# A change to a kernel

A Trainium2 kernel in raw Bass. Each change is traced through the code before it is run; then its result is given, and at the end why.

## The inputs

From the reference program:

~~~python
kernel_name = 'mk_metaformer_d1_conv_nchw256_r4_f57372'
_drawn_inputs = setup_inputs
def setup_inputs(seed: int=0):
    np.random.seed(seed)
    _w = jnp.asarray
    def _rec_inputs():
        import jax
        import jax.numpy as jnp
        _gk = jax.random.key(seed)
        x = -7.109e-05 + 0.9999 * jax.random.normal(jax.random.fold_in(_gk, 1), (16, 64, 32, 32), jnp.float32)
        return x
    x = _rec_inputs()
    def _L0_conv_setup():
        import jax, jax.numpy as jnp
        import numpy as np
        B, C, H, W_ = (16, 64, 32, 32)
        key = jax.random.key(seed)
        k1, k2 = jax.random.split(key)
        x = jax.random.normal(k1, (B, C, H, W_), dtype=jnp.float32)
        Wm = jax.random.normal(k2, (C, C), dtype=jnp.float32) * (1.0 / np.sqrt(C))
        b = jnp.zeros((C,), dtype=jnp.float32)
        return {'x': x, 'W': Wm, 'b': b}
    _L0_conv_all = _L0_conv_setup()
    _L0_conv_in = {k: v for k, v in _L0_conv_all.items() if k in ('W', 'b')}
    del _L0_conv_all
    def _L0_ffn_setup():
        import math
        import jax, jax.numpy as jnp
        import numpy as np
        CAPACITY_FACTOR = 1.25
        key = jax.random.key(seed)
        ks = jax.random.split(key, 5)
        B, L, D, F, E = (8, 2048, 64, 256, 8)
        h = jax.random.normal(ks[0], (B, L, D), dtype=jnp.float32)
        gate_w = jax.random.normal(ks[1], (D, E), dtype=jnp.float32) * 0.02
        gate_b = jnp.zeros((E,), dtype=jnp.float32)
        w1 = jax.random.normal(ks[2], (E, D, F), dtype=jnp.float32) * (1.0 / math.sqrt(D))
        b1 = jnp.zeros((E, F), dtype=jnp.float32)
        w2 = jax.random.normal(ks[3], (E, F, D), dtype=jnp.float32) * (1.0 / math.sqrt(F))
        b2 = jnp.zeros((E, D), dtype=jnp.float32)
        return {'h': h, 'gate_w': gate_w, 'gate_b': gate_b, 'w1': w1, 'b1': b1, 'w2': w2, 'b2': b2}
    _L0_ffn_all = _L0_ffn_setup()
    _L0_ffn_in = {k: v for k, v in _L0_ffn_all.items() if k in ('gate_w', 'gate_b', 'w1', 'b1', 'w2', 'b2')}
    del _L0_ffn_all
    return {'x': x, 'L0_conv_W': _L0_conv_in['W'], 'L0_conv_b': _L0_conv_in['b'], 'L0_ffn_gate_w': _L0_ffn_in['gate_w'], 'L0_ffn_gate_b': _L0_ffn_in['gate_b'], 'L0_ffn_w1': _L0_ffn_in['w1'], 'L0_ffn_b1': _L0_ffn_in['b1'], 'L0_ffn_w2': _L0_ffn_in['w2'], 'L0_ffn_b2': _L0_ffn_in['b2']}
def setup_inputs(seed=0):
    import zlib
    import numpy as np
    out = dict(_drawn_inputs(seed))
    spreads = {'L0_conv_b': (0.0, 0.529),
     'L0_ffn_gate_b': (0.0, 0.1),
     'L0_ffn_b1': (0.0, 0.8),
     'L0_ffn_b2': (0.0, 0.8)}
    factors = {}
    for name, (base, spread) in spreads.items():
        noise = np.random.default_rng([zlib.crc32(name.encode()), seed]).standard_normal(out[name].shape)
        drawn = base * np.exp(spread * noise) if base else spread * noise
        out[name] = jnp.asarray(drawn.astype(out[name].dtype))
    for name, factor in factors.items():
        out[name] = (out[name] * factor).astype(out[name].dtype)
    return out
~~~

## The kernel

This version passes the check below. Parts that the changes do not touch are left out, as marked.

~~~python
import concourse.bass as bass
from concourse import mybir
from contextlib import ExitStack
NB, C, HW = 16, 64, 1024
P = 128
NG = NB // 2
TT = HW // P
S = 2 * TT
E, F = 8, 256
NTOK = NB * HW
CAP = -(-NTOK * 5 // (4 * E))
SLOTS = E * CAP
ROW = C + 2
ST = CAP // P
UT = 4
NU = ST // UT
YG = 4
SIDE = 32
SURE = 1
class Group:
    def __init__(self, loop, offset):
        self.g = 2 * loop + offset
        self.u = offset % 2
        self.half = loop + offset // 2
class Turn:
    def __init__(self, loop, offset, front=True, back=True, ahead=True):
        self.i = 2 * loop + offset
        self.front = Group(loop, offset) if front else None
        self.back = Group(loop, offset - 1) if back else None
        self.ahead = Group(loop, offset + 1) if ahead else None
def unit_at(k, local):
    k, local = k + local // (2 * NU), local % (2 * NU)
    return k, local, 2 * NU * k + local, 2 * k + local // NU, local // NU, local % NU, local % 2
def build(nc, x, conv_w, conv_b, gate_w, gate_b, w1, b1, w2, b2, const, dft, out):
    fp32, bf16, u32, i32 = mybir.dt.float32, mybir.dt.bfloat16, mybir.dt.uint32, mybir.dt.int32
    ALU, ACT, AX = mybir.AluOpType, mybir.ActivationFunctionType, mybir.AxisListType
    slot_rows = nc.dram_tensor("slot_rows", (SLOTS, ROW), fp32, kind="Internal").ap()
    token_out = nc.dram_tensor("token_out", (NTOK, C), fp32, kind="Internal").ap()
    x_rows = x.rearrange("b c h w -> (b c) (h w)")
    out_rows = out.rearrange("b c h w -> (b c) (h w)")
    with ExitStack() as ctx:
        def sb(name, shape, dt=fp32):
            return ctx.enter_context(nc.sbuf_tensor(name, shape, dt))
        def ps(name, shape):
            return ctx.enter_context(nc.psum_tensor(name, shape, fp32))
        def sem(name):
            return ctx.enter_context(nc.semaphore(name))
# ... lines 48 to 53 left out
        ident, centre, before, ones, dft_rows, own_q, scan_keep, e_less_8, token_of = views
# ... lines 55 to 74 left out
        sq1 = sb("sq1", [P, S, C])
        xn = sb("xn", [P, S, C])
        mix = sb("mix", [P, S, C])
        x1 = sb("x1", [P, S, C])
# ... lines 79 to 82 left out
        squares = [sb(f"squares{i}", [P, S]) for i in range(2)]
        variance = [sb(f"variance{i}", [P, S]) for i in range(2)]
        logvar = [sb(f"logvar{i}", [P, S]) for i in range(2)]
        root = [sb(f"root{i}", [P, S]) for i in range(2)]
        newton = [sb(f"newton{i}", [P, S]) for i in range(2)]
        rstd = [sb(f"rstd{i}", [P, S]) for i in range(2)]
        mean_n = sb("mean_n", [P, S])
        col = sb("col", [C, 2])
        colb = sb("colb", [C, 2, P])
        mean_q = sb("mean_q", [P, 4, S])
        row_freq = sb("row_freq", [4 * S, 2 * P])
        cf_exp = sb("cf_exp", [C, 2])
        cf_den = sb("cf_den", [C, 2])
# ... lines 96 to 104 left out
        den = sb("den", [P, S])
        pick = sb("pick", [P, S])
        hot = sb("hot", [P, 2, E, TT])
        run = sb("run", [P, 2, E, TT])
        counts_held = sb("counts_held", [P, E], i32)
        carry = sb("carry", [P, E])
        start = sb("start", [P, 2, E])
        place = sb("place", [P, 2, E, TT])
        own = sb("own", [P, 2, E, TT])
        rank = sb("rank", [P, S])
        slot_f = sb("slot_f", [P, S])
        over = sb("over", [P, S])
        token_f = sb("token_f", [P, S])
# ... lines 118 to 134 left out
        def flat(tile):
            return tile[:].rearrange("p s c -> p (s c)")[:, 0:HW]
        y_in = [x_in[0][:], x_in[1][:], flat(rows[0]), flat(rows[1])]
        o_sb = [flat(mix), flat(sq2), flat(x1), flat(xn)]
        psX = ps("psX", [P, HW])
        psC = ps("psC", [P, HW])
        psD = ps("psD", [P, HW])
        psT = ps("psT", [P, 512])
        psM = ps("psM", [P, 512])
        p_freq = psT[0:4 * S, 0:2 * P]
        p_col = psT[0:C, 256:258]
        p_z = psT[0:C, 258:260]
        p_cf = psT[:, 0:P]
        p_sf = psM[:, 0:C]
        p_log = psM[:, P:2 * P]
        p_base = psD[:, 512:512 + 2 * E]
        p_sum = psD[:, 512 + 2 * E:512 + 3 * E]
        centre_in = sem("centre_in")
        token_counted = sem("token_counted")
        const_in = sem("const_in")
        gw_zero = sem("gw_zero")
        warm_set = sem("warm_set")
        eps_set = sem("eps_set")
# ... lines 158 to 168 left out
        x_loaded = [sem(f"x_loaded{i}") for i in range(2)]
        x_centred = sem("x_centred")
        x_turned = sem("x_turned")
        squared1 = sem("squared1")
        squared2 = sem("squared2")
        xn_done = sem("xn_done")
        mean_done = sem("mean_done")
        col_mm = sem("col_mm")
        col_done = sem("col_done")
        freq_mm = sem("freq_mm")
        freq_done = sem("freq_done")
        cf_mm = sem("cf_mm")
        cf_exp_done = sem("cf_exp_done")
# ... lines 182 to 184 left out
        colb_done = sem("colb_done")
        cf_read = sem("cf_read")
        squares_summed = [sem(f"squares_summed{i}") for i in range(2)]
        log_done = [sem(f"log_done{i}") for i in range(2)]
        root_done = [sem(f"root_done{i}") for i in range(2)]
        mean_split = sem("mean_split")
        x1_done = sem("x1_done")
        x1_kept = sem("x1_kept")
        x1_turned = sem("x1_turned")
        x1T_done = sem("x1T_done")
        x1_centred = sem("x1_centred")
        logits_mm = sem("logits_mm")
        logits_read = sem("logits_read")
        below_done = sem("below_done")
        exp_done = sem("exp_done")
        numbered = sem("numbered")
        run_done = sem("run_done")
        base_mm = sem("base_mm")
        base_read = sem("base_read")
        rows_done = sem("rows_done")
        slots_done = sem("slots_done")
        rows_out = [sem(f"rows_out{i}") for i in range(2)]
        dve_step = sem("dve_step")
        first_slots = sem("first_slots")
        slot_loaded = [sem(f"slot_loaded{i}") for i in range(2)]
# ... lines 210 to 227 left out
        out_turned = sem("out_turned")
        out_added = sem("out_added")
        stored = [sem(f"stored{i}") for i in range(YG)]
        N_CONST = 2 * 16
        N_WEIGHTS = 6 * 16
        N_SETUP = 4
        FIRST_STEPS = 7
        TURN_STEPS = 25
        LAST_STEPS = 18
        SET_STEPS = 4
        A_STEPS = SET_STEPS + FIRST_STEPS + (NG - 1) * TURN_STEPS - 1 + LAST_STEPS
        def wait_past(engine, semaphore, value):
            if not isinstance(value, int) or value > 0:
                engine.wait_ge(semaphore, value)
        def each_turn(engine, body):
            body(Turn(0, 0, back=False))
            body(Turn(0, 1))
            body(Turn(0, 2))
            with engine.Fori(1, NG // 2 - 1) as k:
                for o in range(2):
                    body(Turn(k, 1 + o))
            body(Turn(0, NG - 1, ahead=False))
            body(Turn(0, NG, front=False, ahead=False))
        def each_pair(engine, body):
            body(0, False)
            with engine.Fori(1, E // 2 - 1) as k:
                body(k, False)
            body(E // 2 - 1, True)
        FIRST, OTHERS = slice(0, UT), slice(UT, ST)
        def each_out(engine, body):
            for b in range(YG):
                body(b, 0, b)
            with engine.Fori(1, NG // YG) as k:
                for b in range(YG):
                    body(YG * k + b, k, b)
# ... lines 263 to 280 left out
            def load_x(k, u):
                sp.wait_ge(x_turned, 2 * k + u + 1)
                sp.dma_start(x_in[u][:], x_rows[bass.ds((2 * k + u + 2) * P, P), :]).then_inc(x_loaded[u], 16)
# ... lines 284 to 293 left out
            def load_slots(k, u):
                sp.dma_start(slot_in[u][:], slot_rows[bass.ds((2 * k + u) * CAP, CAP), :]
                             .rearrange("(j p) c -> p j c", p=P)).then_inc(slot_loaded[u], 16)
            def load_weights(k, u):
                e = 2 * k + u
                for a in range(2):
                    sp.dma_start(w1_in[u][a * C:(a + 1) * C, :], w1[bass.ds(e, 1), :, :]
                                 .rearrange("a d f -> (a d) f")).then_inc(w_loaded[u], 16)
                sp.dma_start(w2_in[u][:], w2[bass.ds(e, 1), :, :]
                             .rearrange("a (h f) c -> f (a h) c", h=2)).then_inc(w_loaded[u], 16)
# ... lines 304 to 318 left out
            def load_y(g, u):
                sp.dma_start(y_in[u], token_out[bass.ds(g * S * P, S * P), :]
                             .rearrange("(p j) c -> p (j c)", p=P)).then_inc(y_loaded[u], 16)
# ... lines 322 to 333 left out
        def _(pool):
            nc.gpsimd.iota(token_i[:], pattern=[[1, S]], base=0, channel_multiplier=S).then_inc(token_counted, 1)
            pool.wait_ge(slot_init, E * 16)
            def start(work):
                pool.sem_inc(work, 1)
# ... lines 339 to 342 left out
            def dispatch(T):
                G = T.back
# ... lines 345 to 350 left out
                for s in range(S):
                    pool.indirect_dma_start(
                        out=slot_rows, out_offset=bass.IndirectOffsetOnAxis(ap=slots[G.u][:, s:s + 1], axis=0),
                        in_=rows[G.u][:, s, :], in_offset=None,
                        bounds_check=last_slot, oob_is_err=False).then_inc(rows_out[G.u], 16)
            each_turn(pool, dispatch)
            nc.gpsimd.memset(pool_mark[:], 0.0).then_inc(all_sent, 1)
# ... lines 358 to 362 left out
            def landed(b):
                pool.wait_ge(y_out[b], sent[b])
                pool.sem_inc(y_free, 1)
            def pair(k, last):
                for local in range(2 * NU):
# ... lines 368 to 371 left out
                    def scatter(i):
                        pool.indirect_dma_start(
                            out=token_out, out_offset=bass.IndirectOffsetOnAxis(ap=ids[:, UT * b + i, 1:2], axis=0),
                            in_=ys[b][:, i, :], in_offset=None,
                            bounds_check=last_token, oob_is_err=False).then_inc(y_out[b], 16)
                        if b >= SURE:
                            pool.reg_add(sent[b], sent[b], 16)
# ... lines 379 to 393 left out
        def _(act):
            act.dma_start(kc[:, 0:2 * P], const[:, 0:2 * P]).then_inc(centre_in, 16)
            act.preload_act_table_set("natural_log_exp_and_others")
            def square_ahead(G):
                act.wait_ge(x_centred, G.g + 1)
                wait_past(act, squares_summed[0], G.g)
                nc.scalar.activation(sq1[:].rearrange("p s c -> p (s c)"), psC[:], ACT.Square).then_inc(squared1, 1)
            def rough_root(G, norm):
                act.wait_ge(squares_summed[norm], G.g + 1)
                nc.scalar.activation(logvar[norm][:], squares[norm][:], ACT.Ln, bias=eps[norm][:, 0:1],
                                     scale=1.0 / C).then_inc(log_done[norm], 1)
                act.wait_ge(log_done[norm], G.g + 1)
                nc.scalar.activation(root[norm][:], logvar[norm][:], ACT.Exp, scale=-0.5).then_inc(root_done[norm], 1)
            def a_turn(T):
# ... lines 408 to 413 left out
                if T.front:
                    act.wait_ge(freq_mm, i + 1)
                    nc.scalar.copy(row_freq[:], p_freq).then_inc(freq_done, 1)
                    nc.scalar.activation(cf_exp[:], p_z, ACT.Exp, bias=ncb[:, 0:1], scale=-1.0).then_inc(cf_exp_done, 1)
                    act.wait_ge(cf_col_done, i + 1)
                    nc.scalar.copy(colb[:], cf_col[:].unsqueeze(2).to_broadcast([C, 2, P])).then_inc(colb_done, 1)
                if T.back:
                    act.wait_ge(below_done, i)
                    nc.scalar.activation(expo[:], below[:], ACT.Exp).then_inc(exp_done, 1)
                if T.ahead:
                    square_ahead(T.ahead)
                for half in range(2):
                    if T.front:
                        if half == 0:
                            wait_past(act, x1_kept, i)
                        act.wait_ge(x1_turned, 2 * i + half + 1)
                        nc.scalar.copy(x1T[:, 512 * half:512 * (half + 1)], psT[:]).then_inc(x1T_done, 1)
                    if T.ahead and half == 0:
                        rough_root(T.ahead, 0)
                if T.front:
                    act.wait_ge(x1T_done, 2 * i + 2)
                    nc.scalar.copy(x1T_all[:, bass.ds(i, 1), :].rearrange("p a n -> p (a n)"),
                                   x1T[:]).then_inc(x1_kept, 1)
                    for half in range(2):
                        act.wait_ge(x1_centred, 2 * i + half + 1)
                        wait_past(act, squares_summed[1], i)
                        nc.scalar.activation(sq2[:, 8 * half:8 * half + 8, :].rearrange("p s c -> p (s c)"),
                                             psD[:, 512 * half:512 * (half + 1)], ACT.Square).then_inc(squared2, 1)
            act.wait_ge(eps_set, 2)
            square_ahead(Group(0, 0))
            rough_root(Group(0, 0), 0)
            act.wait_ge(setup_mm, N_SETUP)
            nc.scalar.copy(cgw[:], psM[:, 0:2 * E]).then_inc(setup_done, 1)
            nc.scalar.copy(cwT[:], psM[0:C, 64:64 + C]).then_inc(setup_done, 1)
            nc.scalar.mul(ncb[:], psM[0:C, 128:129], -1.0).then_inc(setup_done, 1)
            nc.scalar.copy(b1_cols[:], psM[:, 256:256 + 2 * E]).then_inc(setup_done, 1)
            each_turn(act, a_turn)
            def flatten(k, u, cols=slice(0, ST)):
                if cols.stop == UT:
                    act.wait_ge(first_slots, 16)
                else:
                    act.wait_ge(slot_loaded[u], 16 * (k + 1))
                wait_past(act, slots_turned, (2 * k + u - 1) * NU)
                nc.scalar.copy(x_flat[u][:, C * cols.start:C * cols.stop].rearrange("p (j c) -> p j c", c=C),
                               slot_in[u][:, cols, 0:C]).then_inc(x_first_flat if cols.stop == UT else x_flat_done, 1)
            def take_turned(k, local):
                k, local, n, e, u, j, w = unit_at(k, local)
                act.wait_ge(slots_turned, n + 1)
                wait_past(act, hid_mm, n - 1)
                nc.scalar.copy(xT[w][:], (psT, psM)[w][:, 0:2 * P]).then_inc(xT_done, 1)
            def relu(k, local):
                k, local, n, e, u, j, w = unit_at(k, local)
                if j == 0:
                    act.wait_ge(b1_done, e + 1)
                act.wait_ge(hid_mm, n + 1)
                wait_past(act, y_mm, n - 1)
                for half in range(2):
                    last = nc.scalar.activation(
                        hid[w][:, half, :, :],
                        (psX, psC)[w][:].rearrange("p (a h n) -> p h a n", a=2, h=2)[:, half, :, :],
                        ACT.Relu, bias=b1_in[u][:, half:half + 1])
                last.then_inc(hid_done, 1)
            def take_y(k, local):
                k, local, n, e, u, j, w = unit_at(k, local)
                act.wait_ge(y_mm, n + 1)
                wait_past(act, y_turned, n - 1)
                nc.scalar.copy(yT[w][:], psD[:, 512 * w:512 * w + 2 * P]).then_inc(yT_done, 1)
            flatten(0, 0, FIRST)
            take_turned(0, 0)
# ... lines 483 to 501 left out
            def store(g, k, b):
                act.wait_ge(out_added, g + 1)
                act.dma_start(out_rows[bass.ds(g * P, P), :], o_sb[b]).then_inc(stored[b], 16)
            each_out(act, store)
        @block.vector
        def _(dve):
# ... lines 508 to 512 left out
            nc.vector.memset(empty_row[:], 1.0).then_inc(empty_set, 1)
            nc.vector.memset(carry[:], 0.0).then_inc(dve_step, 1)
            dve.wait_ge(weights_in, N_WEIGHTS)
            nc.vector.tensor_copy(gb[:], gb8[:].unsqueeze(1).unsqueeze(3)
                                  .to_broadcast([P, 2, E, TT])).then_inc(dve_step, 1)
            dve.wait_ge(centre_in, 16)
            dve.wait_ge(const_in, N_CONST)
# ... lines 520 to 523 left out
            class Steps:
                def __init__(self, base):
                    self.base, self.n = base, 0
                def done(self, instruction):
                    instruction.then_inc(dve_step, 1)
                    self.n += 1
                    return self.n
                def wait(self, n):
                    dve.wait_ge(dve_step, self.base + n)
            def sum_squares(st, i, norm, eps_value):
                nc.vector.tensor_reduce(squares[norm][:], (sq1, sq2)[norm][:], AX.X, ALU.add).then_inc(
                    squares_summed[norm], 1)
                dve.wait_ge(squares_summed[norm], i + 1)
                return st.done(nc.vector.tensor_scalar(variance[norm][:], squares[norm][:], 1.0 / C, eps_value,
                                                       ALU.mult, ALU.add))
            def newton_step(st, i, norm):
                y, q = root[norm][:], newton[norm][:]
                dve.wait_ge(root_done[norm], i + 1)
                st.wait(st.done(nc.vector.tensor_tensor(q, y, y, ALU.mult)))
                st.wait(st.done(nc.vector.scalar_tensor_tensor(q, q, -0.5, variance[norm][:], ALU.mult, ALU.mult)))
                st.wait(st.done(nc.vector.scalar_tensor_tensor(rstd[norm][:], q, 1.5, y, ALU.add, ALU.mult)))
            def over_c(tile):
                return tile.unsqueeze(2).to_broadcast([P, S, C])
            def thc(tile):
                return tile.rearrange("p (t h) c -> p t h c", h=2)
            def ht_e(tile):
                return tile[:].rearrange("p h e t -> p h t e")
            def th(tile):
                return tile[:].rearrange("p (t h) -> p h t", h=2)
            def over_e(tile):
                return th(tile).unsqueeze(2).to_broadcast([P, 2, E, TT])
            def a_turn(T):
                if isinstance(T.i, int) and T.i == 0:
                    st = Steps(SET_STEPS)
                else:
                    st = Steps(SET_STEPS + FIRST_STEPS + TURN_STEPS * (T.i - 1) - (0 if T.front else 1))
                i = T.i
                u = T.back.u if T.back else None
                def normalise():
                    newton_step(st, i, 0)
                    nc.vector.tensor_tensor(xn[:], psC[:].rearrange("p (s c) -> p s c", c=C), over_c(rstd[0][:]),
                                            ALU.mult).then_inc(xn_done, 1)
                    dve.wait_ge(xn_done, i + 1)
                    nc.vector.tensor_reduce(mean_n[:], xn[:], AX.X, ALU.add).then_inc(mean_done, 1)
                    dve.wait_ge(mean_done, i + 1)
                    nc.vector.tensor_tensor(mean_q[:], mean_n[:].unsqueeze(1).to_broadcast([P, 4, S]),
                                            own_q.unsqueeze(2).to_broadcast([P, 4, S]),
                                            ALU.mult).then_inc(mean_split, 1)
                def choose():
                    dve.wait_ge(squared2, 2 * i)
                    sum_squares(st, i - 1, 1, 1e-5)
                    newton_step(st, i - 1, 1)
                    wait_past(dve, rows_out[u], T.back.half * S * 16)
                    nc.vector.tensor_tensor(rows[u][:, :, 0:C], psD[:].rearrange("p (s c) -> p s c", c=C),
                                            over_c(rstd[1][:]), ALU.mult).then_inc(rows_done, 1)
                    dve.wait_ge(logits_mm, i)
                    nc.vector.tensor_tensor(
                        lg[:].rearrange("p h e t -> p t h e"), p_log.rearrange("p (t h e) -> p t h e", t=TT, h=2),
                        rstd[1][:].rearrange("p (t h) -> p t h", h=2).unsqueeze(3).to_broadcast([P, TT, 2, E]),
                        ALU.mult).then_inc(logits_read, 1)
                    nc.vector.tensor_copy(rows[u][:].bitcast(u32)[:, :, C + 1], token_f[:]).then_inc(numbered, 1)
                    dve.wait_ge(logits_read, i)
                    st.wait(st.done(nc.vector.tensor_tensor(lgb[:], lg[:], gb[:], ALU.add)))
                    st.wait(st.done(nc.vector.tensor_reduce(th(top), ht_e(lgb), AX.X, ALU.max)))
                    nc.vector.tensor_tensor(below[:], lgb[:], over_e(top), ALU.subtract).then_inc(below_done, 1)
                def gate():
                    dve.wait_ge(cf_exp_done, i + 1)
                    st.wait(st.done(nc.vector.tensor_scalar(cf_den[:], cf_exp[:], 1.0, None, ALU.add)))
                    nc.vector.reciprocal(cf_col[:], cf_den[:]).then_inc(cf_col_done, 1)
                def number():
                    dve.wait_ge(numbered, i)
                    st.done(nc.vector.tensor_scalar(token_f[:], token_f[:], float(S * P), None, ALU.add))
                    dve.wait_ge(below_done, i)
                    st.wait(st.done(nc.vector.scalar_tensor_tensor(
                        cand[:].rearrange("p h e t -> p (h e t)"), below[:].rearrange("p h e t -> p (h e t)"), 0.0,
                        e_less_8, ALU.is_equal, ALU.mult)))
                    st.wait(st.done(nc.vector.tensor_reduce(th(pick), ht_e(cand), AX.X, ALU.min)))
                    st.wait(st.done(nc.vector.tensor_tensor(hot[:], cand[:], over_e(pick), ALU.is_equal)))
                    nc.vector.tensor_tensor_scan(run[:].rearrange("p h e t -> p (h e t)"), scan_keep,
                                                 hot[:].rearrange("p h e t -> p (h e t)"), 0.0,
                                                 ALU.mult, ALU.add).then_inc(run_done, 1)
                    dve.wait_ge(exp_done, i)
                    st.wait(st.done(nc.vector.tensor_reduce(th(den), ht_e(expo), AX.X, ALU.add)))
                    st.done(nc.vector.reciprocal(rows[u][:, :, C], den[:]))
                def mix_in():
                    dve.wait_ge(sf_mm, i + 1)
                    nc.vector.tensor_tensor(
                        sf_all[:], p_sf.rearrange("p (h q t) -> p h q t", h=2, q=4),
                        own_q.unsqueeze(1).unsqueeze(3).to_broadcast([P, 2, 4, TT]), ALU.mult).then_inc(sf_read, 1)
                    dve.wait_ge(sf_read, i + 1)
                    st.wait(st.done(nc.vector.tensor_reduce(th(sf), sf_all[:].rearrange("p h q t -> p h t q"),
                                                            AX.X, ALU.add)))
                    dve.wait_ge(cf_mm, i + 1)
                    nc.vector.tensor_tensor(
                        thc(mix[:]), p_cf.rearrange("p (h c) -> p h c", h=2).unsqueeze(1).to_broadcast([P, TT, 2, C]),
                        thc(over_c(sf[:])), ALU.add).then_inc(cf_read, 1)
                    dve.wait_ge(cf_read, i + 1)
                    st.wait(st.done(nc.vector.tensor_tensor(mix[:], mix[:], xn[:], ALU.mult)))
                    dve.wait_ge(x_turned, i + 1)
                    wait_past(dve, x1_turned, 2 * i)
                    nc.vector.tensor_tensor(x1[:], mix[:], psX[:].rearrange("p (s c) -> p s c", c=C),
                                            ALU.add).then_inc(x1_done, 1)
                def square_next():
                    dve.wait_ge(squared1, i + 2)
                    sum_squares(st, i + 1, 0, 1e-6)
                def place_rows():
                    dve.wait_ge(base_mm, i)
                    st.wait(st.done(nc.vector.tensor_tensor(
                        start[:], p_base.rearrange("p (h e) -> p h e", h=2),
                        carry[:].unsqueeze(1).to_broadcast([P, 2, E]), ALU.add)))
                    nc.vector.tensor_tensor(carry[:], carry[:], p_sum, ALU.add).then_inc(base_read, 1)
                    st.wait(st.done(nc.vector.tensor_tensor(
                        place[:], run[:], start[:].unsqueeze(3).to_broadcast([P, 2, E, TT]), ALU.add)))
                    st.wait(st.done(nc.vector.tensor_tensor(own[:], place[:], hot[:], ALU.mult)))
                    st.wait(st.done(nc.vector.tensor_reduce(th(rank), ht_e(own), AX.X, ALU.add)))
                    st.done(nc.vector.scalar_tensor_tensor(slot_f[:], pick[:], float(CAP), rank[:], ALU.mult, ALU.add))
                    st.wait(st.done(nc.vector.tensor_scalar(over[:], rank[:], float(CAP), float(1 << 20),
                                                            ALU.is_gt, ALU.mult)))
                    nc.vector.scalar_tensor_tensor(slots[u][:], slot_f[:], float(E * CAP - 1), over[:], ALU.add,
                                                   ALU.add).then_inc(slots_done, 1)
                first = isinstance(i, int) and i in (1, 2)
                if T.front:
                    normalise()
# ... lines 647 to 654 left out
                if T.front:
                    mix_in()
                if T.ahead:
                    square_next()
                if T.back and not first:
                    place_rows()
                assert st.n == (FIRST_STEPS if not T.back else LAST_STEPS if not T.front else
                                TURN_STEPS if T.ahead else TURN_STEPS - 1)
            st = Steps(SET_STEPS - 1)
            dve.wait_ge(squared1, 1)
            st.wait(sum_squares(st, 0, 0, 1e-6))
            each_turn(dve, a_turn)
            nc.vector.tensor_copy(counts_held[:], carry[:]).then_inc(counts_ready, 1)
            dve.wait_ge(b2_in, 16)
            def note(k, u):
                e = 2 * k + u
                dve.wait_ge(slot_loaded[u], 16 * (k + 1))
                for b in range(SURE):
                    wait_past(dve, y_out[b], (e - 1) * UT * 16)
                wait_past(dve, y_free, (e - 1) * (NU - SURE))
                nc.vector.tensor_copy(meta[u][:], slot_in[u][:, :, C:C + 2]).then_inc(meta_done, 1)
            def bias_ahead(k, u):
                nc.vector.tensor_copy(b1_in[u][:], b1_cols[:, bass.ds((2 * k + u) * 2, 2)]).then_inc(b1_done, 1)
            def scaled(k, local, st):
# ... lines 679 to 687 left out
                nc.vector.tensor_tensor(
                    with_b2[:], psD[:, 512 * w + 2 * P:512 * w + 2 * P + UT * C].rearrange("p (i c) -> p i c", c=C),
                    b2_all[:, bass.ds(e, 1), :].to_broadcast([P, UT, C]), ALU.add).then_inc(y_read, 1)
                dve.wait_ge(y_read, n + 1)
                st.wait(st.done(nc.vector.tensor_tensor(
                    y[:], with_b2[:], meta[u][:, UT * j:UT * (j + 1), 0:1].to_broadcast([P, UT, C]), ALU.mult)))
            def guard(k, local, st):
                k, local, n, e, u, j, w = unit_at(k, local)
                y = ys[local % NU]
                nc.vector.tensor_scalar(bad[:], y[:], 0.0, 0.0, ALU.mult, ALU.not_equal)
                nc.vector.tensor_scalar(neg[:], y[:], 0.0, -1e4, ALU.is_lt, ALU.mult)
                st.wait(st.done(nc.vector.tensor_scalar(pos[:], y[:], 0.0, 1e4, ALU.is_gt, ALU.mult)))
                st.wait(st.done(nc.vector.tensor_tensor(edge[:], neg[:], pos[:], ALU.add)))
            def replace(k, local):
                k, local, n, e, u, j, w = unit_at(k, local)
                flat = "p i c -> p (i c)"
                nc.vector.copy_predicated(ys[local % NU][:].rearrange(flat), bad[:].bitcast(u32).rearrange(flat),
                                          edge[:].rearrange(flat)).then_inc(y_done, 1)
# ... lines 706 to 722 left out
            def add_output(g, k, b):
                dve.wait_ge(out_turned, g + 1)
                wait_past(dve, stored[b], k * 16)
                nc.vector.tensor_tensor(
                    o_sb[b].rearrange("q (p t) -> q t p", t=TT),
                    (psX, psC)[b % 2][:].rearrange("q (t p) -> q t p", t=TT),
                    x1T_all[:, bass.ds(g, 1), :].rearrange("q a (t p) -> q (a t) p", t=TT),
                    ALU.add).then_inc(out_added, 1)
            each_out(dve, add_output)
        @block.tensor
        def _(pe):
            def pixels(G):
                return x_in[G.u][:].rearrange("q (p t) -> q t p", t=TT)
            def keep_busy(bank, times):
                for _ in range(times):
                    nc.tensor.matmul(bank[:, 0:4 * P], ident_b[:], ident_b[:].unsqueeze(1).to_broadcast([P, 4, P]),
                                     start=True, stop=True)
            def centre_ahead(G, half):
                if half == 0:
                    pe.wait_ge(x_loaded[G.u], 16 * (G.half + 1))
                    wait_past(pe, xn_done, G.g)
                for t in range(half * TT // 2, (half + 1) * TT // 2):
                    last = nc.tensor.matmul(psC[:, t * P:(t + 1) * P], pixels(G)[:, t, :], centre,
                                            start=True, stop=True)
                if half == 1:
                    last.then_inc(x_centred, 1)
            def turn_x(G):
                wait_past(pe, x1_done, G.g)
                for t in range(TT):
                    last = nc.tensor.transpose(psX[:, t * P:(t + 1) * P], pixels(G)[:, t, :], ident)
                last.then_inc(x_turned, 1)
            def a_turn(T):
                i = T.i
                opening = isinstance(i, int) and i == 0
                early = isinstance(i, int) and i in (1, 2)
                def sum_counts():
                    pe.wait_ge(run_done, i)
                    pe.wait_ge(rows_done, i)
                    counts = run[:].rearrange("p h e t -> p (h e) t")[:, :, TT - 1]
                    nc.tensor.matmul(p_base[:, 0:E], before, counts[:, 0:E], start=True, stop=True)
                    nc.tensor.matmul(p_base[:, E:], before, counts[:, E:], start=True, stop=False)
                    nc.tensor.matmul(p_base[:, E:], ones, counts[:, 0:E], start=False, stop=True)
                    nc.tensor.matmul(p_sum, ones, counts[:, 0:E], start=True, stop=False)
                    nc.tensor.matmul(p_sum, ones, counts[:, E:], start=False, stop=True).then_inc(base_mm, 1)
                if T.front:
                    pe.wait_ge(xn_done, i + 1)
                    wait_past(pe, x1T_done, 2 * i)
                    for h in range(2):
                        last = nc.tensor.matmul(p_col[:, h:h + 1], xn[0:1, h, :], ones[0:1, 0:1], start=True, stop=True)
                    last.then_inc(col_mm, 1)
                if T.back:
                    pe.wait_ge(sf_read, i)
                    for t in range(TT):
                        last = nc.tensor.matmul(p_log[:, t * 2 * E:(t + 1) * 2 * E], x1T[:, t * P:(t + 1) * P], cgw[:],
                                                start=True, stop=True)
                    last.then_inc(logits_mm, 1)
                if T.ahead and not opening:
                    centre_ahead(T.ahead, 0)
                if T.front:
                    pe.wait_ge(mean_split, i + 1)
                    pe.wait_ge(col_done, i + 1)
                    nc.tensor.matmul(p_freq, mean_q[:].rearrange("p q s -> p (q s)"), dft_rows, start=True, stop=True)
                    nc.tensor.matmul(p_z, cwT[:], col[:], start=True, stop=True).then_inc(freq_mm, 1)
                if T.ahead and not opening:
                    centre_ahead(T.ahead, 1)
                if T.front:
                    if early:
                        sum_counts()
                    if not opening:
                        turn_x(T.front)
                    pe.wait_ge(freq_done, i + 1)
                    wait_past(pe, logits_read, i)
                    for a in range(2):
                        last = nc.tensor.matmul(p_sf, row_freq[:, a * P:(a + 1) * P], dft_cols[:, a, :],
                                                start=(a == 0), stop=(a == 1))
                    last.then_inc(sf_mm, 1)
                    pe.wait_ge(colb_done, i + 1)
                    for h in range(2):
                        last = nc.tensor.matmul(p_cf[:, h * C:(h + 1) * C], colb[:, h, :], ident[0:C, 0:C],
                                                start=True, stop=True)
                    last.then_inc(cf_mm, 1)
                if opening:
                    for half in range(2):
                        centre_ahead(T.ahead, half)
                if T.back and not early:
                    sum_counts()
                if T.front:
                    pe.wait_ge(sf_read, i + 1)
                    if not opening and not early:
                        keep_busy(psM, 12)
                    pe.wait_ge(x1_done, i + 1)
                    def turn_half(half):
                        for a in range(TT // 2):
                            t = half * TT // 2 + a
                            last = nc.tensor.transpose(psT[:, a * P:(a + 1) * P],
                                                       x1[:, 2 * t:2 * t + 2, :].rearrange("p s c -> p (s c)"), ident)
                        last.then_inc(x1_turned, 1)
                    def centre_half(half):
                        for t in range(half * TT // 2, (half + 1) * TT // 2):
                            last = nc.tensor.matmul(psD[:, t * P:(t + 1) * P], x1T[:, t * P:(t + 1) * P], centre,
                                                    start=True, stop=True)
                        last.then_inc(x1_centred, 1)
                    turn_half(0)
                    pe.wait_ge(x1T_done, 2 * i + 1)
                    turn_half(1)
                    centre_half(0)
                    wait_past(pe, base_read, i)
                    pe.wait_ge(x1T_done, 2 * i + 2)
                    centre_half(1)
            pe.wait_ge(warm_set, 1)
            for _ in range(9):
                nc.tensor.matmul(psD[:, 0:4 * P], warm[:, 0:P], warm[:], start=True, stop=True)
            pe.wait_ge(centre_in, 16)
            for half in range(2):
# ... lines 837 to 839 left out
            pe.wait_ge(weights_in, N_WEIGHTS)
            nc.tensor.matmul(psM[:, 0:2 * E], centre, gw[:], start=True, stop=True).then_inc(setup_mm, 1)
            nc.tensor.transpose(psM[0:C, 64:64 + C], cw[:], ident[0:C, 0:C]).then_inc(setup_mm, 1)
            nc.tensor.matmul(psM[0:C, 128:129], cb[:], ones[0:1, 0:1], start=True, stop=True).then_inc(setup_mm, 1)
            nc.tensor.transpose(psM[:, 256:256 + 2 * E], b1_rows[:], ident[0:2 * E, 0:2 * E]).then_inc(setup_mm, 1)
            pe.wait_ge(setup_done, N_SETUP)
            pe.wait_ge(ident_ready, 1)
# ... lines 847 to 874 left out
            def down(k, local):
                k, local, n, e, u, j, w = unit_at(k, local)
                pe.wait_ge(hid_done, n + 1)
                wait_past(pe, y_read, n - 1)
                for half in range(2):
                    for a in range(2):
                        last = nc.tensor.matmul(psD[a * C:(a + 1) * C, 512 * w:512 * w + 2 * P], w2_in[u][:, half, :],
                                                hid[w][:, half, a, :], start=(half == 0), stop=(half == 1))
                last.then_inc(y_mm, 1)
            def back(k, local):
                k, local, n, e, u, j, w = unit_at(k, local)
                pe.wait_ge(yT_done, n + 1)
                for i in range(UT // 2):
                    at = 512 * w + 2 * P + i * P
                    last = nc.tensor.transpose(psD[:, at:at + P], yT[w][:, i * P:(i + 1) * P], ident)
                last.then_inc(y_turned, 1)
# ... lines 891 to 920 left out
            def turn_output(g, k, b):
                pe.wait_ge(y_loaded[b], 16 * (k + 1))
                wait_past(pe, out_added, g - 1)
                for t in range(TT):
                    last = nc.tensor.transpose((psX, psC)[b % 2][:, t * P:(t + 1) * P],
                                               y_in[b][:, t * P:(t + 1) * P], ident)
                last.then_inc(out_turned, 1)
            each_out(pe, turn_output)
_INS = ["x", "L0_conv_W", "L0_conv_b", "L0_ffn_gate_w", "L0_ffn_gate_b", "L0_ffn_w1", "L0_ffn_b1", "L0_ffn_w2",
# ... lines 930 to 936 left out
    before = (p[:, None] < p[None, :]).astype(float)
    ones = np.ones((P, P))
# ... lines 939 to 955 left out
def kernel(**inputs):
# ... lines 957 to 963 left out
    for name, a in [(n, inputs[n]) for n in _INS] + [("const", const), ("dft", dft)]:
        a = _np.ascontiguousarray(a)
        arrays[f"in_{name}_dram"] = a
        args.append(nc.dram_tensor(f"in_{name}_dram", a.shape, _mybir.dt.from_np(a.dtype), kind="ExternalInput").ap())
    args.append(nc.dram_tensor("out_dram", (NB, C, 32, 32), _mybir.dt.float32, kind="ExternalOutput").ap())
# ... lines 969 to 972 left out
~~~

## The check

Each version is built for the chip and then run in the instruction-level simulator with its race detector on. The run must end, and the outputs must be finite and agree with the reference within bounds. A version can fail by a data race, a semaphore race, a deadlock, NaN or inf, wrong values, a read of memory that it has not written, or a refusal by the build. The simulator fills memory that was never written with NaN and refuses most reads of bytes that still belong to an earlier tile. The race detector takes semaphore waits and drains, with what follows from them, as order. Queue order serves between TensorE's matmuls and transposes, except in the row-tile case below; on another engine it does not order a compute instruction's write after an earlier compute instruction's read, whatever the distance. It also counts as data races, when nothing orders them, two engines on one PSUM bank and 32-partition quadrant, reads included; two matmuls from different row tiles of one tiling mode into one bank and quadrant; and two Pool instructions in which different Q7 cores both read or both write the same 16 partitions, the cores being counted from each operand's start partition. A wait on an engine's compute instruction covers its earlier compute instructions. Most reads of SBUF or PSUM bytes last written under another tensor's name are refused, padding included.

## Change 1, to the kernel above

~~~diff
--- before.py
+++ after.py
@@ -86,6 +86,7 @@
         root = [sb(f"root{i}", [P, S]) for i in range(2)]
         newton = [sb(f"newton{i}", [P, S]) for i in range(2)]
         rstd = [sb(f"rstd{i}", [P, S]) for i in range(2)]
+        mean_c = sb("mean_c", [P, S])
         mean_n = sb("mean_n", [P, S])
         col = sb("col", [C, 2])
         colb = sb("colb", [C, 2, P])
@@ -108,6 +109,7 @@
         run = sb("run", [P, 2, E, TT])
         counts_held = sb("counts_held", [P, E], i32)
         carry = sb("carry", [P, E])
+        carry_half = sb("carry_half", [P, E])
         start = sb("start", [P, 2, E])
         place = sb("place", [P, 2, E, TT])
         own = sb("own", [P, 2, E, TT])
@@ -148,7 +150,7 @@
         p_sf = psM[:, 0:C]
         p_log = psM[:, P:2 * P]
         p_base = psD[:, 512:512 + 2 * E]
-        p_sum = psD[:, 512 + 2 * E:512 + 3 * E]
+        p_sum = psD[:, 512 + 2 * E:512 + 4 * E]
         centre_in = sem("centre_in")
         token_counted = sem("token_counted")
         const_in = sem("const_in")
@@ -172,6 +174,9 @@
         squared1 = sem("squared1")
         squared2 = sem("squared2")
         xn_done = sem("xn_done")
+        half_summed = sem("half_summed")
+        half_squared = sem("half_squared")
+        mean_summed = sem("mean_summed")
         mean_done = sem("mean_done")
         col_mm = sem("col_mm")
         col_done = sem("col_done")
@@ -188,6 +193,7 @@
         log_done = [sem(f"log_done{i}") for i in range(2)]
         root_done = [sem(f"root_done{i}") for i in range(2)]
         mean_split = sem("mean_split")
+        x1_half_done = sem("x1_half_done")
         x1_done = sem("x1_done")
         x1_kept = sem("x1_kept")
         x1_turned = sem("x1_turned")
@@ -231,9 +237,9 @@
         N_CONST = 2 * 16
         N_WEIGHTS = 6 * 16
         N_SETUP = 4
-        FIRST_STEPS = 7
-        TURN_STEPS = 25
-        LAST_STEPS = 18
+        FIRST_STEPS = 8
+        TURN_STEPS = 26
+        LAST_STEPS = 19
         SET_STEPS = 4
         A_STEPS = SET_STEPS + FIRST_STEPS + (NG - 1) * TURN_STEPS - 1 + LAST_STEPS
         def wait_past(engine, semaphore, value):
@@ -420,7 +426,7 @@
                 if T.back:
                     act.wait_ge(below_done, i)
                     nc.scalar.activation(expo[:], below[:], ACT.Exp).then_inc(exp_done, 1)
-                if T.ahead:
+                if T.ahead and T.back:
                     square_ahead(T.ahead)
                 for half in range(2):
                     if T.front:
@@ -429,7 +435,12 @@
                         act.wait_ge(x1_turned, 2 * i + half + 1)
                         nc.scalar.copy(x1T[:, 512 * half:512 * (half + 1)], psT[:]).then_inc(x1T_done, 1)
                     if T.ahead and half == 0:
-                        rough_root(T.ahead, 0)
+                        if T.back is None:
+                            square_ahead(T.ahead)
+                        else:
+                            rough_root(T.ahead, 0)
+                if T.ahead and T.back is None:
+                    rough_root(T.ahead, 0)
                 if T.front:
                     act.wait_ge(x1T_done, 2 * i + 2)
                     nc.scalar.copy(x1T_all[:, bass.ds(i, 1), :].rearrange("p a n -> p (a n)"),
@@ -440,7 +451,11 @@
                         nc.scalar.activation(sq2[:, 8 * half:8 * half + 8, :].rearrange("p s c -> p (s c)"),
                                              psD[:, 512 * half:512 * (half + 1)], ACT.Square).then_inc(squared2, 1)
             act.wait_ge(eps_set, 2)
-            square_ahead(Group(0, 0))
+            act.wait_ge(x_centred, 1)
+            squared = sq1[:].rearrange("p s c -> p (s c)")
+            nc.scalar.activation(squared[:, 0:512], psC[:, 0:512], ACT.Square).then_inc(half_squared, 1)
+            act.wait_ge(half_summed, 1)
+            nc.scalar.activation(squared[:, 512:], psC[:, 512:], ACT.Square).then_inc(squared1, 1)
             rough_root(Group(0, 0), 0)
             act.wait_ge(setup_mm, N_SETUP)
             nc.scalar.copy(cgw[:], psM[:, 0:2 * E]).then_inc(setup_done, 1)
@@ -561,14 +576,14 @@
                 u = T.back.u if T.back else None
                 def normalise():
                     newton_step(st, i, 0)
-                    nc.vector.tensor_tensor(xn[:], psC[:].rearrange("p (s c) -> p s c", c=C), over_c(rstd[0][:]),
-                                            ALU.mult).then_inc(xn_done, 1)
-                    dve.wait_ge(xn_done, i + 1)
-                    nc.vector.tensor_reduce(mean_n[:], xn[:], AX.X, ALU.add).then_inc(mean_done, 1)
+                    dve.wait_ge(mean_summed, i + 1)
+                    nc.vector.tensor_tensor(mean_n[:], mean_c[:], rstd[0][:], ALU.mult).then_inc(mean_done, 1)
                     dve.wait_ge(mean_done, i + 1)
                     nc.vector.tensor_tensor(mean_q[:], mean_n[:].unsqueeze(1).to_broadcast([P, 4, S]),
                                             own_q.unsqueeze(2).to_broadcast([P, 4, S]),
                                             ALU.mult).then_inc(mean_split, 1)
+                    nc.vector.tensor_tensor(xn[:], psC[:].rearrange("p (s c) -> p s c", c=C), over_c(rstd[0][:]),
+                                            ALU.mult).then_inc(xn_done, 1)
                 def choose():
                     dve.wait_ge(squared2, 2 * i)
                     sum_squares(st, i - 1, 1, 1e-5)
@@ -618,22 +633,36 @@
                         thc(mix[:]), p_cf.rearrange("p (h c) -> p h c", h=2).unsqueeze(1).to_broadcast([P, TT, 2, C]),
                         thc(over_c(sf[:])), ALU.add).then_inc(cf_read, 1)
                     dve.wait_ge(cf_read, i + 1)
-                    st.wait(st.done(nc.vector.tensor_tensor(mix[:], mix[:], xn[:], ALU.mult)))
+                    dve.wait_ge(xn_done, i + 1)
                     dve.wait_ge(x_turned, i + 1)
                     wait_past(dve, x1_turned, 2 * i)
-                    nc.vector.tensor_tensor(x1[:], mix[:], psX[:].rearrange("p (s c) -> p s c", c=C),
-                                            ALU.add).then_inc(x1_done, 1)
+                    def add_mix(part, done):
+                        st.wait(st.done(nc.vector.tensor_tensor(mix[:, part, :], mix[:, part, :], xn[:, part, :],
+                                                                ALU.mult)))
+                        nc.vector.tensor_tensor(x1[:, part, :], mix[:, part, :],
+                                                psX[:].rearrange("p (s c) -> p s c", c=C)[:, part, :],
+                                                ALU.add).then_inc(done, 1)
+                    if T.back is None:
+                        add_mix(slice(0, S // 2), x1_half_done)
+                        add_mix(slice(S // 2, S), x1_done)
+                    else:
+                        add_mix(slice(0, S), x1_done)
                 def square_next():
                     dve.wait_ge(squared1, i + 2)
                     sum_squares(st, i + 1, 0, 1e-6)
+                    nc.vector.tensor_reduce(mean_c[:], psC[:].rearrange("p (s c) -> p s c", c=C), AX.X,
+                                            ALU.add).then_inc(mean_summed, 1)
                 def place_rows():
                     dve.wait_ge(base_mm, i)
                     st.wait(st.done(nc.vector.tensor_tensor(
                         start[:], p_base.rearrange("p (h e) -> p h e", h=2),
                         carry[:].unsqueeze(1).to_broadcast([P, 2, E]), ALU.add)))
-                    nc.vector.tensor_tensor(carry[:], carry[:], p_sum, ALU.add).then_inc(base_read, 1)
-                    st.wait(st.done(nc.vector.tensor_tensor(
-                        place[:], run[:], start[:].unsqueeze(3).to_broadcast([P, 2, E, TT]), ALU.add)))
+                    halfway = st.done(nc.vector.tensor_tensor(carry_half[:], carry[:], p_sum[:, 0:E], ALU.add))
+                    placed = st.done(nc.vector.tensor_tensor(
+                        place[:], run[:], start[:].unsqueeze(3).to_broadcast([P, 2, E, TT]), ALU.add))
+                    st.wait(halfway)
+                    nc.vector.tensor_tensor(carry[:], carry_half[:], p_sum[:, E:], ALU.add).then_inc(base_read, 1)
+                    st.wait(placed)
                     st.wait(st.done(nc.vector.tensor_tensor(own[:], place[:], hot[:], ALU.mult)))
                     st.wait(st.done(nc.vector.tensor_reduce(th(rank), ht_e(own), AX.X, ALU.add)))
                     st.done(nc.vector.scalar_tensor_tensor(slot_f[:], pick[:], float(CAP), rank[:], ALU.mult, ALU.add))
@@ -661,6 +690,13 @@
                 assert st.n == (FIRST_STEPS if not T.back else LAST_STEPS if not T.front else
                                 TURN_STEPS if T.ahead else TURN_STEPS - 1)
             st = Steps(SET_STEPS - 1)
+            centred = psC[:].rearrange("p (s c) -> p s c", c=C)
+            dve.wait_ge(x_centred, 1)
+            nc.vector.tensor_reduce(mean_c[:, S // 2:], centred[:, S // 2:, :], AX.X, ALU.add).then_inc(half_summed, 1)
+            dve.wait_ge(half_squared, 1)
+            nc.vector.tensor_reduce(mean_c[:, 0:S // 2], centred[:, 0:S // 2, :], AX.X,
+                                    ALU.add).then_inc(mean_summed, 1)
+            dve.wait_ge(half_summed, 1)
             dve.wait_ge(squared1, 1)
             st.wait(sum_squares(st, 0, 0, 1e-6))
             each_turn(dve, a_turn)
@@ -759,11 +795,12 @@
                     pe.wait_ge(run_done, i)
                     pe.wait_ge(rows_done, i)
                     counts = run[:].rearrange("p h e t -> p (h e) t")[:, :, TT - 1]
-                    nc.tensor.matmul(p_base[:, 0:E], before, counts[:, 0:E], start=True, stop=True)
-                    nc.tensor.matmul(p_base[:, E:], before, counts[:, E:], start=True, stop=False)
+                    nc.tensor.matmul(p_base, before, counts, start=True, stop=False)
                     nc.tensor.matmul(p_base[:, E:], ones, counts[:, 0:E], start=False, stop=True)
-                    nc.tensor.matmul(p_sum, ones, counts[:, 0:E], start=True, stop=False)
-                    nc.tensor.matmul(p_sum, ones, counts[:, E:], start=False, stop=True).then_inc(base_mm, 1)
+                    nc.tensor.matmul(p_sum, ones, counts, start=True, stop=True).then_inc(base_mm, 1)
+                if opening:
+                    pe.wait_ge(mean_split, 1)
+                    nc.tensor.matmul(p_freq, mean_q[:].rearrange("p q s -> p (q s)"), dft_rows, start=True, stop=True)
                 if T.front:
                     pe.wait_ge(xn_done, i + 1)
                     wait_past(pe, x1T_done, 2 * i)
@@ -779,9 +816,12 @@
                 if T.ahead and not opening:
                     centre_ahead(T.ahead, 0)
                 if T.front:
-                    pe.wait_ge(mean_split, i + 1)
+                    if not opening:
+                        pe.wait_ge(mean_split, i + 1)
                     pe.wait_ge(col_done, i + 1)
-                    nc.tensor.matmul(p_freq, mean_q[:].rearrange("p q s -> p (q s)"), dft_rows, start=True, stop=True)
+                    if not opening:
+                        nc.tensor.matmul(p_freq, mean_q[:].rearrange("p q s -> p (q s)"), dft_rows,
+                                         start=True, stop=True)
                     nc.tensor.matmul(p_z, cwT[:], col[:], start=True, stop=True).then_inc(freq_mm, 1)
                 if T.ahead and not opening:
                     centre_ahead(T.ahead, 1)
@@ -802,15 +842,17 @@
                                                 start=True, stop=True)
                     last.then_inc(cf_mm, 1)
                 if opening:
-                    for half in range(2):
-                        centre_ahead(T.ahead, half)
+                    centre_ahead(T.ahead, 0)
                 if T.back and not early:
                     sum_counts()
                 if T.front:
                     pe.wait_ge(sf_read, i + 1)
                     if not opening and not early:
                         keep_busy(psM, 12)
-                    pe.wait_ge(x1_done, i + 1)
+                    if opening:
+                        pe.wait_ge(x1_half_done, 1)
+                    else:
+                        pe.wait_ge(x1_done, i + 1)
                     def turn_half(half):
                         for a in range(TT // 2):
                             t = half * TT // 2 + a
@@ -823,6 +865,9 @@
                                                     start=True, stop=True)
                         last.then_inc(x1_centred, 1)
                     turn_half(0)
+                    if opening:
+                        centre_ahead(T.ahead, 1)
+                        pe.wait_ge(x1_done, 1)
                     pe.wait_ge(x1T_done, 2 * i + 1)
                     turn_half(1)
                     centre_half(0)
~~~

### Trace

1. Hunks in order.
- SBUF `mean_c` [128,16] and `carry_half` [128,8] are new.
- `p_sum` widens to psD columns 528:544, in psD's second bank beside `p_base` (512:528).
- New semaphores: `half_summed`, `half_squared`, `mean_summed`, `x1_half_done`.
- Step constants become 8, 26, 19.
- ACT `a_turn`: in turn 0 `square_ahead` moves after the half-0 x1T copy, `rough_root` after half 1.
- ACT prologue: the Square of psC is split by bank.
- DVE `normalise`: `mean_n = mean_c * rstd[0]`; `xn` is written last.
- `mix_in`: waits on `xn_done`; split in halves in turn 0.
- `square_next`: adds a reduce of psC into `mean_c`.
- `place_rows`: the carry update goes through `carry_half`.
- DVE prologue: two half reduces of psC.
- PE `sum_counts`: three matmuls; turn 0 gets an early `p_freq`, a split `centre_ahead` and a wait on `x1_half_done`.

2. Step counts. Old counts: normalise 3, gate 1, mix_in 2, square_next 1 give 7; choose 6, number 6, place_rows 6 give 18. Now turn 0 has two `add_mix` steps, so mix_in 3 and total 8. `place_rows` counts start, halfway, placed, own, rank, slot_f, over: 7, so the back part is 19. A middle turn is 3+1+2+1+19 = 26; turn 7 (no ahead) 25; turn 8 is 19. Bases: turn 1 starts at 4+8 = 12; turn 8 at 12+26·7−1 = 193, and turns 1–6 give 156 plus 25 gives 181, 12+181 = 193. All agree.

3. Prologue banks. Each psC row is 1024 fp32, two banks. The Trainium skill, PSUM page, says two engines on one bank and quadrant collide even when both read. Is any pair unordered? ACT reads the first bank while DVE reads `centred[:, 8:, :]`, columns 512:1024, the second bank. ACT's second-bank read follows `act.wait_ge(half_summed, 1)`. DVE's first-bank read follows `dve.wait_ge(half_squared, 1)`. Each wait depends on an instruction issued before the other engine's wait, so no cycle forms. PE's `centre_ahead(T.ahead, 0)` waits for `xn_done` ≥ 1, which follows both Squares through `squared1`, `squares_summed[0]` and `root_done[0]`. The call that raises `x_centred` to 1 lies partly in lines 837 to 839, left out.

4. First read of `mean_c`. Columns 8:16 are covered by `dve.wait_ge(half_summed, 1)`, columns 0:8 by `dve.wait_ge(mean_summed, i + 1)` at i=0. All 16 columns are written. Counts: prologue 1, `square_next` in turns 0–6 brings 8; turn 7 waits for 8. The count matches.

5. Overwrite of `mean_c` in `square_next`. Is it ordered after the `mean_n` read? `dve.wait_ge(mean_done, i + 1)` earlier in the same turn closes it. The psC read follows `dve.wait_ge(squared1, i + 2)`, so ACT's Square and PE's centring are complete. The next PE write of psC waits for `xn_done` ≥ i+2, a later DVE instruction, which covers the reduce. The next ACT read follows that PE write. Value: Σ psC · rstd equals Σ xn up to rounding, since rstd is constant over c.

6. `xn` now written last. Its earlier readers: the mix multiply of turn i−1, waited by `st.wait`; the PE `p_col` matmuls of turn i−1, which precede `sf_mm`, waited in mix_in of turn i−1. Its new DVE reader has `dve.wait_ge(xn_done, i + 1)`. The removed `xn_done` wait used to cover the `mean_n` and `mean_q` writes; the `st.wait` calls of `newton_step` cover earlier DVE reads of `mean_n`, and `sf_mm` covers PE's read of `mean_q`. `rstd[0]` is next written in turn i+1, after the `xn_done` wait in mix_in. Any other readers of `xn` in lines 647 to 654 are left out.

7. `sum_counts` flags. The first matmul has 16 moving columns and `start=True`: it clears the bank's bits and sets columns 512:528. The second, `start=False` on 520:528, finds its bits set and adds the half-0 totals. The third, `start=True`, clears bits only and writes 528:544; nothing accumulates afterwards. The Trainium skill, PSUM page, warns about two groups open in one bank; here the first ends before the second starts. `stop=True` falls on a sub-range only, and that page gives the last flag no hardware effect. `carry = (carry + p_sum[0:8]) + p_sum[8:16]` equals the old sum. Each DVE instruction has one PSUM input. Columns 536:544 belong to the region `choose` reads, covered by `pe.wait_ge(rows_done, i)`, and `centre_half(1)` waits for `base_read`.

8. `carry` ordering. The write follows `st.wait(halfway)`, which also covers the `start` read. The next read of `carry`, in turn i+1, is covered by `st.wait` on `own`, a later DVE instruction. The next write of `carry_half` follows `st.wait(start)` of that turn. The final `counts_held` copy follows the waited `over` step. `own` follows `st.wait(placed)`.

9. Early `p_freq` in turn 0. It writes psT partitions 0:64, columns 0:256, after `mean_split` ≥ 1. The `p_col` matmuls follow on TensorE; they take K=1 from partition 0, the same first row tile, and matmuls complete in program order according to the Trainium skill, TensorE page. The reader of `p_col` comes after `col_mm`, which covers `p_freq`. Do later `start=True` writes spoil it? They clear bits, not data, and use columns 256:260. ACT's copy waits for `freq_mm` ≥ 1, incremented by the later `p_z`. `mean_split` precedes `xn_done` on DVE, so the wait order holds.

10. Turn 0 progress. DVE: `add_mix` 0:8 raises `x1_half_done`, 8:16 raises `x1_done` to 1, then it waits for `squared1` ≥ 2. PE: `turn_half(0)` reads x1 rows 2t:2t+2 for t=0..3, rows 0:8, exactly the half written. `centre_ahead(1)` raises `x_centred` to 2 with no new wait. ACT: copy half 0, `square_ahead` (waits `x_centred` ≥ 2, `squares_summed[0]` ≥ 1, both met), copy half 1 after `x1_turned` ≥ 2, which needs `x1_done` ≥ 1 and `x1T_done` ≥ 1, both reached. `rough_root` needs `squares_summed[0]` ≥ 2, which DVE gives after `squared1` = 2. The `x1T_all` copy and sq2 come next; DVE needs `squared2` only in turn 1. No cycle appears.

11. Turn 0 banks. `centre_ahead(1)` writes psC's second bank; `xn_done` ≥ 1 was waited earlier on PE. DVE meanwhile reads psX and ACT reads psT, different banks. `turn_half(0)` overwrites `p_cf` in psT; `x1_half_done` follows `cf_read` and, through `sf_mm` and `cf_col_done`, ACT's reads of `p_freq` and `p_z`. `turn_x` of turn 1 waits for `x1_done` ≥ 1, after both psX half reads. Does the reload of `x_in[1]` pass the later centring? It waits for `x_turned` ≥ 2, raised in turn 1 after it.

12. Weighing. Counts agree, no wait cycle shows, and every new access has an ordering wait. The riskiest are the bank-split psC reads in the prologue, closed by `act.wait_ge(half_summed, 1)` and `dve.wait_ge(half_squared, 1)`, and the `square_next` reduce, closed by `dve.wait_ge(squared1, i + 2)`. The residual risk lies in the omitted lines and in the group that stops on a sub-range. The version is expected to pass.

Verdict before the run: it passes the check (chance of passing: 80 in 100).

### Result

The version passed the check. It also gave the right result on a Trainium2 chip.

## Why change 1 passed

A near version failed with a data race:

~~~text
PsumBankConflict: PSUM bank conflict (core 0): DVE READ(psD) and the earlier PE WRITE(psD) both use PSUM bank 5, partitions 0-31, and nothing orders them: the earlier instruction is PE instruction #85 and engine DVE is only synchronized with PE instructions through #83.
Prior Instruction I-3156 :  PE Matmult out=[dt.float32@psD_set+528:[[1024, 128], [1, 8]]] in=[dt.float32@run_set+71:[[128, 128], [8, 8]], dt.float32@kc_set+384:[[1044, 128], [1, 128]]] start_tensor_calc=False stop_tensor_calc=True tile_size=(128, 128) tile_position=(0, 0)  update:S[sum_mm]++1
[cut]
~~~

From that version to this one (the hunks that bear on the fault; 2 others are left out):

~~~diff
--- before.py
+++ after.py
@@ -150,5 +151,5 @@
         p_log = psM[:, P:2 * P]
         p_base = psD[:, 512:512 + 2 * E]
-        p_sum = psD[:, 512 + 2 * E:512 + 3 * E]
+        p_sum = psD[:, 512 + 2 * E:512 + 4 * E]
         centre_in = sem("centre_in")
         token_counted = sem("token_counted")
@@ -206,5 +207,4 @@
         run_done = sem("run_done")
         base_mm = sem("base_mm")
-        sum_mm = sem("sum_mm")
         base_read = sem("base_read")
         rows_done = sem("rows_done")
@@ -658,8 +658,9 @@
                         start[:], p_base.rearrange("p (h e) -> p h e", h=2),
                         carry[:].unsqueeze(1).to_broadcast([P, 2, E]), ALU.add)))
+                    halfway = st.done(nc.vector.tensor_tensor(carry_half[:], carry[:], p_sum[:, 0:E], ALU.add))
                     placed = st.done(nc.vector.tensor_tensor(
                         place[:], run[:], start[:].unsqueeze(3).to_broadcast([P, 2, E, TT]), ALU.add))
-                    dve.wait_ge(sum_mm, i)
-                    nc.vector.tensor_tensor(carry[:], carry[:], p_sum, ALU.add).then_inc(base_read, 1)
+                    st.wait(halfway)
+                    nc.vector.tensor_tensor(carry[:], carry_half[:], p_sum[:, E:], ALU.add).then_inc(base_read, 1)
                     st.wait(placed)
                     st.wait(st.done(nc.vector.tensor_tensor(own[:], place[:], hot[:], ALU.mult)))
@@ -796,7 +797,6 @@
                     counts = run[:].rearrange("p h e t -> p (h e) t")[:, :, TT - 1]
                     nc.tensor.matmul(p_base, before, counts, start=True, stop=False)
-                    nc.tensor.matmul(p_base[:, E:], ones, counts[:, 0:E], start=False, stop=True).then_inc(base_mm, 1)
-                    nc.tensor.matmul(p_sum, ones, counts[:, 0:E], start=True, stop=False)
-                    nc.tensor.matmul(p_sum, ones, counts[:, E:], start=False, stop=True).then_inc(sum_mm, 1)
+                    nc.tensor.matmul(p_base[:, E:], ones, counts[:, 0:E], start=False, stop=True)
+                    nc.tensor.matmul(p_sum, ones, counts, start=True, stop=True).then_inc(base_mm, 1)
                 if opening:
                     pe.wait_ge(mean_split, 1)
~~~

The tightest place is psD's second bank, where `p_base` (columns 512:528) and `p_sum` (528:544) sit together. `sum_counts` writes both on TensorE, and `place_rows` reads `p_base` on VectorE after `dve.wait_ge(base_mm, i)`. The rule, from the check: two engines may not use one bank and quadrant unordered, even at different columns.

The line that keeps it right is `nc.tensor.matmul(p_sum, ones, counts, start=True, stop=True).then_inc(base_mm, 1)`. The increment sits on the last of the three matmuls, so the wait covers every write of `sum_counts` to that bank. The kernel before the change was protected the same way, by its fifth matmul.

The near version moved `base_mm` to the second matmul and left two `p_sum` matmuls behind it, under `sum_mm`. The message matches: VectorE is synchronized through #83, the unordered write is #85, two instructions later, `out=psD_set+528`, `update:S[sum_mm]++1`, bank 5, partitions 0-31. The reading instruction is cut; the only psD read that the printed code places between `dve.wait_ge(base_mm, i)` and `dve.wait_ge(sum_mm, i)` is the `start` addition from `p_base`.

This version shortens the tail instead: one 16-column matmul with no accumulation, the two halves added on VectorE through `carry_half`, ordered by `st.wait(halfway)`. It also gave the right result on the chip; the near version on the chip: not run.

The trace in hindsight. The forecast was right, but the closest risk went untested. Step 1 placed `p_sum` beside `p_base` in one bank; step 7 checked flags, values and the later overwrite, yet never asked whether `dve.wait_ge(base_mm, i)` covers the last matmul into that bank. Steps 2, 3, 8 and 10 carried the forecast; step 12 ranked the psC reads as riskiest instead.

Steps 3 and 6 rested on left-out lines, as did step 2's order of calls, step 9's reader of `p_col` and step 11's `cf_col_done` chain. The pass settles those doubts, and with them the `stop=True` on a sub-range for these inputs.

To carry over. When matmuls that write one PSUM bank and quadrant are merged, split or given new semaphores, check that the wait of the first reader of that bank and quadrant on another engine covers the last matmul writing it, or that every matmul it does not cover waits for that reader, even where the columns differ.
